# A change to a kernel

A Trainium2 kernel in Tile for eight cores. Each change is traced through the code before it is run; then its result is given, and at the end why.

## The inputs

From the reference program:

~~~python
kernel_name = 'mk_perceiver_d1_seqx_r4_af3934'
~~~

The reference program's inputs, by name, type and shape, before any split over the cores:

~~~text
x: bfloat16 [1, 128, 256]
ctx_1024: bfloat16 [1, 12544, 256]
L0_xattn_Wqkv: bfloat16 [768, 256]
L0_xattn_Wout: bfloat16 [256, 256]
L0_xattn_b_out: bfloat16 [256]
L0_xattn_Wgate: bfloat16 [256, 256]
L0_xattn_b_gate: bfloat16 [256]
L0_xattn_gamma: bfloat16 [256]
L0_xattn_beta: bfloat16 [256]
L0_attn_wq: bfloat16 [256, 256]
L0_attn_wk: bfloat16 [256, 256]
L0_attn_wv: bfloat16 [256, 256]
L0_attn_wo: bfloat16 [256, 256]
L0_attn_gq: bfloat16 [256]
L0_attn_gk: bfloat16 [256]
L0_attn_gv: bfloat16 [256]
L0_attn_go: bfloat16 [256]
L0_ffn_w1: bfloat16 [1024, 256]
L0_ffn_b1: bfloat16 [1024]
L0_ffn_w2: bfloat16 [256, 1024]
L0_ffn_b2: bfloat16 [256]
~~~

## The kernel

This version passes the check below. Parts that the changes do not touch are left out, as marked.

~~~python
import math
import numpy as np
import ml_dtypes
import concourse.bass as bass
import concourse.tile as tile
from concourse import mybir
BF = mybir.dt.bfloat16
F16 = mybir.dt.float16
F32 = mybir.dt.float32
A = mybir.AluOpType
F = mybir.ActivationFunctionType
AX = mybir.AxisListType
G8 = [list(range(8))]
NK = 1568
NT = 12
MAGIC = 1536.0
MAN = {mybir.EngineType.PE, mybir.EngineType.Activation, mybir.EngineType.DVE, mybir.EngineType.Pool}
def input_shard_spec():
    return {}
def _tables():
    b = ml_dtypes.bfloat16
    inv = 1.0 / 10000.0 ** (np.arange(0, 16, 2) / 16.0)
    p = np.arange(128)
    loc = np.stack([(t // 6) * 768 + p * 6 + t % 6 for t in range(NT)], 1)
    loct = np.arange(NT * 128, NK)
    def cs(k):
        ang = k[..., None] * inv
        c, s = np.cos(ang), np.sin(ang)
        return np.concatenate([s, s, c, c], -1)
    def hat(k, nb):
        pos = (k + 0.5) / 98.0 - 0.5
        j0 = np.floor(pos)
        n0 = (j0 + 1).astype(int) - nb
        h = np.zeros(k.shape + (16,))
        np.put_along_axis(h, n0[..., None], (1.0 - (pos - j0))[..., None], -1)
        np.put_along_axis(h, n0[..., None] + 1, (pos - j0)[..., None], -1)
        return h
    pf = p.astype(np.float32)
    d = np.abs(pf[None, :] - pf[:, None])
    b128 = np.exp(-d * 0.1) - d * 0.05
    core = np.zeros((8, 128, 448))
    for c in range(8):
        core[c, :, 0:384] = cs(NK * c + loc).reshape(128, 384)
        core[c, 0:32, 384:416] = cs(NK * c + loct)
        for g in range(2):
            idx = np.clip(16 * c - 1 + 8 * g + np.arange(16), 0, 127)
            core[c, :, 416 + 16 * g:432 + 16 * g] = b128[idx].T
    cst = np.zeros((128, C_END), np.uint16)
    def put(o, v):
        v = np.ascontiguousarray(v).view(np.uint16)
        cst[:v.shape[0], o:o + v.shape[1]] = v
    put(C_IDB, np.eye(128).astype(b))
    put(C_IDH, np.eye(128).astype(np.float16))
    angq = p[:, None] * inv[None, :]
    cq, sq = np.cos(angq) * 0.25, np.sin(angq) * 0.25
    put(C_RQ, np.concatenate([cq, cq, -sq, sq], 1).astype(np.float32))
    h12 = np.stack([hat(loc[:, t], 8 * (t // 6)) for t in range(NT)], 1)
    put(C_HAT, h12.reshape(128, 192).astype(np.float16))
    put(C_HTT, hat(loct, 8).astype(np.float16))
    pm = np.zeros((128, 2), np.float32)
    pm[(p // 16) % 2 == 0, 0] = 1.0
    pm[(p // 16) % 2 == 1, 1] = 1.0
    put(C_PM, pm)
    put(C_CM, np.where(p[:, None] > p[None, :], -30000.0, 0.0).astype(b))
    sel = np.zeros((8, 8, 128), np.float32)
    for i in range(8):
        sel[i, i] = 1.0
    return dict(core=core.reshape(1024, 448).astype(np.float16), cst=cst, sel=sel.reshape(8, 1024).astype(b))
C_IDB, C_IDH, C_RQ, C_HAT, C_HTT, C_PM, C_CM, C_END = 0, 128, 256, 320, 512, 528, 532, 660
def kernel(tc, ins, outs):
    nc = tc.nc
    T = {k: nc.inline_tensor(v, name="tab_" + k) for k, v in _tables().items()}
    V, S, P, PE = nc.vector, nc.scalar, nc.gpsimd, nc.tensor
    pid = nc.sync.partition_id()
    with (
        tc.sbuf_pool(name="cst", bufs=1) as cp,
        tc.sbuf_pool(name="wrk", bufs=2) as wp,
        tc.psum_pool(name="ps", bufs=1) as pp,
    ):
        ctr = [0]
        def ct(shape, dt, name):
            return cp.tile(shape, dt, name=name)
        def bank():
            ctr[0] += 1
            return pp.tile([128, 512], F32, name=f"bk{ctr[0]}", tag="bk", bufs=3)
        def spair():
            ctr[0] += 1
            return pp.tile([128, 2, 512], F32, name=f"sp{ctr[0]}", tag="sp", bufs=2)
        ctx = ins["ctx_1024"][0]
        x_sb = ct([128, 256], BF, "x_sb")
        cst = ct([128, C_END], mybir.dt.uint16, "cst")
        wqkv = ct([128, 6, 256], BF, "wqkv")
        cx = ct([128, NT, 256], BF, "cx")
        cxt = ct([32, 256], BF, "cxt")
        core = ct([128, 448], F16, "core")
        gb = ct([128, 2, 2], BF, "gb")
        w4 = ct([128, 4, 2, 256], BF, "w4")
        wout = ct([128, 2, 256], BF, "wout")
        wgate = ct([128, 2, 256], BF, "wgate")
        w1 = ct([128, 8, 256], BF, "w1")
        w2 = ct([128, 2, 1024], BF, "w2")
        b1 = ct([8, 128], BF, "b1")
        b2 = ct([1, 256], BF, "b2")
        bout = ct([1, 256], BF, "bout")
# ... lines 105 to 107 left out
        sel = ct([8, 1024], BF, "sel")
        ident = cst[:, C_IDB:C_IDB + 128].bitcast(BF)
        identh = cst[:, C_IDH:C_IDH + 128].bitcast(F16)
        ropeq = cst[:, C_RQ:C_RQ + 64].bitcast(F32)
        hat = cst[:, C_HAT:C_HAT + 192].bitcast(F16).rearrange("p (t n) -> p t n", n=16)
        hatt = cst[0:32, C_HTT:C_HTT + 16].bitcast(F16)
        pm = cst[:, C_PM:C_PM + 4].bitcast(F32)
        cm = cst[:, C_CM:C_CM + 128].bitcast(BF)
        cs = core[:, 0:384].rearrange("p (t s d) -> p t s d", s=2, d=16)
        cst_t = core[0:32, 384:416].rearrange("p (s d) -> p s d", s=2)
        bq = core[:, 416:448].rearrange("p (g n) -> p g n", g=2)
        gam, bet = gb[:, 0], gb[:, 1]
        def cload(eng, t0, n):
            g, o = t0 // 6, t0 % 6
            eng.dma_start(out=cx[:, t0:t0 + n], in_=ctx[bass.ds(pid * NK + 768 * g, 768), :].rearrange("(p t) c -> p t c", t=6)[:, o:o + n])
        nc.scalar.dma_start(out=x_sb[:], in_=ins["x"][0])
        nc.scalar.dma_start(out=cst[:], in_=T["cst"][:, :])
        nc.scalar.dma_start(out=wqkv[:], in_=ins["L0_xattn_Wqkv"][:, :].rearrange("(t p) c -> p t c", p=128))
        cload(nc.sync, 0, 2)
        nc.sync.dma_start(out=gb[:, 0], in_=ins["L0_xattn_gamma"][:].rearrange("(t p) -> p t", p=128))
        nc.sync.dma_start(out=gb[:, 1], in_=ins["L0_xattn_beta"][:].rearrange("(t p) -> p t", p=128))
        nc.sync.dma_start(out=core[:], in_=T["core"][bass.ds(pid * 128, 128), :])
        cload(nc.sync, 2, 4)
        cload(nc.sync, 6, 6)
        nc.sync.dma_start(out=cxt[:], in_=ctx[bass.ds(pid * NK + NT * 128, 32), :])
        nc.sync.dma_start(out=wout[:], in_=ins["L0_xattn_Wout"][:, :].rearrange("(t p) c -> p t c", p=128))
        nc.sync.dma_start(out=wgate[:], in_=ins["L0_xattn_Wgate"][:, :].rearrange("(t p) c -> p t c", p=128))
        nc.sync.dma_start(out=boutc[:], in_=ins["L0_xattn_b_out"][:].rearrange("(t p) -> p t", p=128))
        nc.sync.dma_start(out=bout[:], in_=ins["L0_xattn_b_out"][:].rearrange("(o p) -> o p", o=1))
        nc.sync.dma_start(out=bgate[:], in_=ins["L0_xattn_b_gate"][:].rearrange("(o p) -> o p", o=1))
        for m, n in enumerate(("wq", "wk", "wv", "wo")):
            nc.sync.dma_start(out=w4[:, m], in_=ins["L0_attn_" + n][:, :].rearrange("(t p) c -> p t c", p=128))
        nc.sync.dma_start(out=w1[:], in_=ins["L0_ffn_w1"][:, :].rearrange("(t p) c -> p t c", p=128))
        nc.sync.dma_start(out=w2[:], in_=ins["L0_ffn_w2"][:, :].rearrange("(t p) c -> p t c", p=128))
        for m, n in enumerate(("gq", "gk", "gv", "go")):
            nc.sync.dma_start(out=gqkvo[:, m], in_=ins["L0_attn_" + n][:].rearrange("(o p) -> o p", o=1).broadcast_to([128, 256]))
        nc.sync.dma_start(out=sel[:], in_=T["sel"][:, :])
        nc.sync.dma_start(out=b1[:], in_=ins["L0_ffn_b1"][:].rearrange("(t p) -> t p", p=128))
        nc.sync.dma_start(out=b2[:], in_=ins["L0_ffn_b2"][:].rearrange("(o p) -> o p", o=1))
        nhalf = ct([128, 4], F32, "nhalf")
        P.memset(nhalf[:], -0.5)
# ... lines 149 to 152 left out
        def rsqrt(out, in_, n):
            P.tensor_tensor(out=out, in0=in_, in1=nhalf[:, :n][:in_.shape[0]], op=A.pow)
        def transp(out, in_):
            k = in_.shape[0]
            PE.transpose(out, in_, ident[:k, :k])
        woT = ct([128, 2, 512], BF, "woT")
        brow = ct([1, 512], BF, "brow")
        wgT = ct([128, 2, 256], BF, "wgT")
        w4T = ct([128, 4, 2, 256], BF, "w4T")
        s127 = ct([128, 4], F32, "s127")
        w1T = ct([128, 2, 8, 128], BF, "w1T")
        w2T = ct([128, 8, 256], BF, "w2T")
        invs = ct([128, 4], F32, "invs")
        asum = ct([128, 4], F32, "asum")
        sw = ct([128, 4], F32, "sw")
        al1 = ct([128, 8], F32, "al1")
        al2 = ct([128, 2], F32, "al2")
        bw1 = ct([128, 8, 256], BF, "bw1")
        bw2 = ct([128, 2, 1024], BF, "bw2")
        fill_s, fill_e = {}, {}
        hold = {}
        def at(t, where, fn, *args):
            where.setdefault(t, []).append(lambda: fn(*args))
        def q1():
            V.tensor_copy(qd[:, 1, :, 0:16], qd[:, 0, :, 0:16])
        def resid():
            V.tensor_scalar(rxh[:], rx[:, 1:2], 0.5, None, op0=A.mult)
            V.tensor_scalar(resh[:], x_sb[:], mvx[:, 0:1], rxh[:], op0=A.subtract, op1=A.mult)
            P.tensor_tensor(out=xres[:], in0=x_sb[:], in1=resh[:], op=A.add)
        def out_a():
            pt = hold["oa"] = bank()[:].bitcast(BF)
            for c2 in range(2):
                for o2 in range(2):
                    transp(pt[:, c2 * 256 + o2 * 128:][:, :128], wout[:, o2, c2 * 128:(c2 + 1) * 128])
                    transp(pt[:, 512 + c2 * 256 + o2 * 128:][:, :128], wgate[:, o2, c2 * 128:(c2 + 1) * 128])
        def out_b():
            pt = hold["oa"]
            V.tensor_scalar(woT[:, :, 0:256], pt[:, 0:512].rearrange("p (a b) -> p a b", a=2), 0.5, None, op0=A.mult)
            V.tensor_copy(wgT[:].rearrange("p a b -> p (a b)"), pt[:, 512:1024])
        def out_c():
            pg = hold["oc"] = bank()
            for c2 in range(2):
                for o2 in range(2):
                    PE.matmul(pg[:, c2 * 256:(c2 + 1) * 256], lhsT=wout[:, o2, c2 * 128:(c2 + 1) * 128], rhs=wgT[:, o2], start=(o2 == 0), stop=(o2 == 1))
        def out_d():
            V.tensor_copy(woT[:, :, 256:512], hold["oc"][:].rearrange("p (a b) -> p a b", a=2))
        def out_e():
            pb = hold["oe"] = bank()
            for o2 in range(2):
                PE.matmul(pb[0:1, 0:256], lhsT=boutc[:, o2:o2 + 1], rhs=wgT[:, o2], start=(o2 == 0), stop=(o2 == 1))
        def out_f():
            V.tensor_scalar(brow[:, 0:256], bout[:], 0.5, None, op0=A.mult)
            V.tensor_tensor(out=brow[:, 256:512], in0=hold["oe"][0:1, 0:256], in1=bgate[:], op=A.add)
        def sc_m(m):
            V.tensor_reduce(asum[:, m:m + 1], w4[:, m].rearrange("p t c -> p (t c)"), axis=AX.X, op=A.add, apply_absolute_value=True)
        def sc_a():
            pb = hold["sc"] = bank()
            PE.matmul(pb[:, 0:4], lhsT=onesf[:], rhs=asum[:], start=True, stop=True)
        def sc_b():
            V.tensor_scalar(sw[:], hold["sc"][:, 0:4], 1.0 / 65536.0, 1e-5, op0=A.mult, op1=A.max)
            V.reciprocal(invs[:], sw[:])
            V.tensor_scalar(s127[:], sw[:], 1.0 / 127.0, None, op0=A.mult)
            V.tensor_scalar(s127[:, 0:1], s127[:, 0:1], 0.25, None, op0=A.mult)
        def te_a(m):
            t1 = hold["t1", m] = wp.tile([128, 512], F16, name="tq1")
            P.tensor_scalar(t1[:], w4[:, m].rearrange("p t c -> p (t c)"), invs[:, m:m + 1], MAGIC, op0=A.mult, op1=A.add)
        def te_b(m):
            t2 = wp.tile([128, 512], F16, name="tq2")
            V.tensor_scalar(t2[:], hold["t1", m][:], MAGIC + 1.0, MAGIC - 1.0, op0=A.min, op1=A.max)
            t3 = hold["t3", m] = wp.tile([128, 512], BF, name="tq3")
            V.tensor_scalar(t3[:], t2[:], MAGIC, None, op0=A.subtract)
        def te_c(m):
            pt = hold["tc", m] = bank()[:].bitcast(BF)
            for c2 in range(2):
                for o2 in range(2):
                    transp(pt[:, c2 * 256 + o2 * 128:][:, :128], hold["t3", m][:, o2 * 256 + c2 * 128:][:, :128])
        def te_d(m):
            V.tensor_copy(w4T[:, m].rearrange("p a b -> p (a b)"), hold["tc", m][:, 0:512])
        def f1_r(t):
            V.tensor_reduce(al1[:, t:t + 1], w1[:, t], axis=AX.X, op=A.add, apply_absolute_value=True)
        def f1_s(hf):
            sl = slice(4 * hf, 4 * hf + 4)
            S.activation(bw1[:, sl], w1[:, sl], F.Sign)
        def f1_m(hf):
            for t in range(4 * hf, 4 * hf + 4):
                V.tensor_scalar(bw1[:, t], bw1[:, t], al1[:, t:t + 1], 1.0 / 256.0, op0=A.mult, op1=A.mult)
        def f1_t(hf):
            for c2 in range(2):
                pt = bank()[:].bitcast(BF)
                for t in range(4):
                    transp(pt[:, t * 128:(t + 1) * 128], bw1[:, 4 * hf + t, c2 * 128:(c2 + 1) * 128])
                dst = w1T[:, c2, 4 * hf:4 * hf + 4].rearrange("p a b -> p (a b)")
                (V.tensor_copy if c2 else S.copy)(dst, pt[:, 0:512])
        def f2_r(d2):
            V.tensor_reduce(al2[:, d2:d2 + 1], w2[:, d2], axis=AX.X, op=A.add, apply_absolute_value=True)
        def f2_s(d2):
            S.activation(bw2[:, d2], w2[:, d2], F.Sign)
        def f2_m(d2):
            V.tensor_scalar(bw2[:, d2], bw2[:, d2], al2[:, d2:d2 + 1], 1.0 / 1024.0, op0=A.mult, op1=A.mult)
        def f2_t(d2):
            for h2 in range(2):
                pt = bank()[:].bitcast(BF)
                for t in range(4):
                    transp(pt[:, t * 128:(t + 1) * 128], bw2[:, d2, (4 * h2 + t) * 128:(4 * h2 + t + 1) * 128])
                (V.tensor_copy if h2 else S.copy)(w2T[:, 4 * h2:4 * h2 + 4, d2 * 128:(d2 + 1) * 128], pt[:, 0:512].rearrange("p (a b) -> p a b", a=4))
        at(0, fill_e, q1)
        at(1, fill_e, lambda: mkqt(1))
        at(2, fill_e, resid)
        at(2, fill_e, out_a)
        at(3, fill_s, out_b)
        at(3, fill_e, out_c)
        at(4, fill_s, out_d)
        at(4, fill_e, out_e)
        at(5, fill_s, out_f)
        for m in range(4):
            at(3 + m, fill_e, sc_m, m)
            at(8 + m, fill_s, te_a, m)
            at(9 + m, fill_s, te_b, m)
            at(9 + m, fill_e, te_c, m)
            at(10 + m, fill_s, te_d, m)
        at(7, fill_e, sc_a)
        at(8, fill_s, sc_b)
        fill_s[8] = fill_s[8][-1:] + fill_s[8][:-1]
        for t in range(8):
            at(6 + t // 2, fill_e, f1_r, t)
        at(10, fill_e, f2_r, 0)
        at(12, fill_e, f2_r, 1)
        for hf in range(2):
            at(99, fill_e, f1_s, hf)
        for hf in range(2):
            at(99, fill_e, f1_m, hf)
            at(99, fill_e, f1_t, hf)
            at(99, fill_e, f2_s, hf)
        for d2 in range(2):
            at(99, fill_e, f2_m, d2)
            at(99, fill_e, f2_t, d2)
        def transph(out, in_):
            k = in_.shape[0]
            PE.transpose(out, in_, identh[:k, :k])
        def stats(dst, src, np_=128):
            st = wp.tile([128, 6], F32, name="st", bufs=6)
            V.bn_stats(st[:np_], src)
            V.bn_aggr(dst, st[:np_])
        kd = ct([128, NT, 16, 32], F16, "kd")
        kdt = ct([32, 16, 32], F16, "kdt")
        wkv = ct([128, 2, 768], BF, "wkv")
        wqT = ct([128, 2, 256], BF, "wqT")
        qd = ct([128, 2, 16, 32], F16, "qd")
        QT = ct([128, 2, 4, 128], F16, "QT")
        O = pp.tile([128, 272], F32, name="O", tag="O", bufs=1)
        mvs, rrs, nms, xns, pts, xTs, KTs, VVs, kps, pbs = {}, {}, {}, {}, {}, {}, {}, {}, {}, {}
        def nkeys(t):
            return 32 if t == NT else 128
        def tiles_of(u):
            return [NT] if u == 6 else [2 * u, 2 * u + 1]
        def xin(t):
            return cxt[:] if t == NT else cx[:, t]
        def st_stats(t):
            u, n = t // 2, nkeys(t)
            if t % 2 == 0:
                mvs[u] = wp.tile([128, 2, 2], F32, name="mv", bufs=4)
            stats(mvs[u][:n, t % 2], xin(t), n)
            if t % 2 == 1 or t == NT:
                w = len(tiles_of(u))
                va = wp.tile([128, 2], F32, name="va", bufs=4)
                V.tensor_scalar(va[:n, :w], mvs[u][:n, :w, 1], 1e-5, None, op0=A.add)
                rrs[u] = wp.tile([128, 2], F32, name="rr", bufs=4)
                rsqrt(rrs[u][:n, :w], va[:n, :w], w)
        def st_nm(u):
            n, w = nkeys(2 * u), len(tiles_of(u))
            nms[u] = wp.tile([128, 2], F32, name="nm", bufs=4)
            V.scalar_tensor_tensor(nms[u][:n, :w], in0=mvs[u][:n, :w, 0], scalar=-1.0, in1=rrs[u][:n, :w], op0=A.mult, op1=A.mult)
        def st_norm(u, eng):
            n = nkeys(2 * u)
            xns[u] = wp.tile([128, 2, 256], BF, name="xn", bufs=3)
            for j, t in enumerate(tiles_of(u)):
                if eng is V:
                    V.tensor_scalar(xns[u][:n, j], xin(t), mvs[u][:n, j, 0:1], rrs[u][:n, j:j + 1], op0=A.subtract, op1=A.mult)
                else:
                    P.tensor_scalar(xns[u][:n, j], xin(t), rrs[u][:n, j:j + 1], nms[u][:n, j:j + 1], op0=A.mult, op1=A.add)
        def st_lnt(u):
            n = nkeys(2 * u)
            pts[u] = bank()[:].bitcast(BF)
            for c2 in range(2):
                for j in range(len(tiles_of(u))):
                    transp(pts[u][:, c2 * 256 + j * n:][:, :n], xns[u][:n, j, c2 * 128:(c2 + 1) * 128])
        def st_xT(u):
            w = nkeys(2 * u) * len(tiles_of(u))
            xTs[u] = wp.tile([128, 2, 256], BF, name="xT", bufs=3)
            for c2 in range(2):
                V.tensor_scalar(xTs[u][:, c2, :w], pts[u][:, c2 * 256:][:, :w], gamf[:, c2:c2 + 1], betf[:, c2:c2 + 1], op0=A.mult, op1=A.add)
        def st_k(t):
            u, j, n = t // 2, t % 2, nkeys(t)
            kp = kps[t] = bank()
            for c2 in range(2):
                PE.matmul(kp[:n, :], lhsT=xTs[u][:, c2, j * 128:j * 128 + n], rhs=wkv[:, c2, 0:512], start=(c2 == 0), stop=(c2 == 1))
        def st_rope(t):
            n = nkeys(t)
            pr = wp.tile([128, 2, 16, 16], F16, name="pr", bufs=3)
            tab = (cst_t if t == NT else cs[:, t]).unsqueeze(2).broadcast_to([n, 2, 16, 16])
            V.tensor_tensor(out=pr[:n], in0=kps[t][:n, :].rearrange("p (s h d) -> p s h d", s=2, d=16), in1=tab, op=A.mult)
            dst = kdt[:, :, 0:16] if t == NT else kd[:, t, :, 0:16]
            (V if t < 2 else P).tensor_tensor(out=dst, in0=pr[:n, 0], in1=pr[:n, 1], op=A.add)
        def st_v(t):
            u, j = t // 2, t % 2
            vp = bank()
            if t == NT:
                for g in range(4):
                    for c2 in range(2):
                        PE.matmul(vp[32 * g:32 * g + 32, 0:64], lhsT=xTs[u][:, c2, 0:32], rhs=wkv[:, c2, 512 + 64 * g:576 + 64 * g], start=(c2 == 0), stop=(c2 == 1))
                for g in range(4):
                    S.copy(VT[32 * g:32 * g + 32, 4 * g:4 * g + 4, 0:16], vp[32 * g:32 * g + 32, 0:64].rearrange("p (h d) -> p h d", d=16))
                return
            for c2 in range(2):
                PE.matmul(vp[:, 0:256], lhsT=xTs[u][:, c2, j * 128:(j + 1) * 128], rhs=wkv[:, c2, 512:768], start=(c2 == 0), stop=(c2 == 1))
            S.copy(VV[:, t % 4, :, 0:16], vp[:, 0:256].rearrange("p (h d) -> p h d", d=16))
        def st_kt(t):
            n = nkeys(t)
            pt = bank()[:].bitcast(F16)
            src = kdt if t == NT else kd[:, t]
            for g in range(4):
                transph(pt[:, g * n:(g + 1) * n], src[:, 4 * g:4 * g + 4].rearrange("p h d -> p (h d)"))
            KTs[t] = wp.tile([128, 4, 128], F16, name="KT", bufs=3)
            V.tensor_copy(KTs[t][:, :, 0:n], pt[:, 0:4 * n].rearrange("p (g k) -> p g k", g=4))
        def st_s(t):
            gi = min(t // 6, 1)
            pbs[t] = []
            for ch in range(2):
# ... lines 381 to 388 left out
                pb = wp.tile([128, 2, 512], BF, name="pb", bufs=4)
# ... lines 390 to 392 left out
        def st_pv(t):
            for ch in range(2):
                pb = pbs[t][ch]
                if t == NT:
                    for b in range(2):
                        i = 2 * ch + b
                        PE.matmul(O[:].rearrange("p (g i d) -> p g i d", g=4, i=4)[:, :, i], lhsT=pb[:, b, 0:128], rhs=VT[:].rearrange("p (g i) d -> p g i d", i=4)[:, :, i], start=False, stop=(i == 3))
                    continue
                for g in range(4):
                    for b in range(2):
                        h = 4 * g + 2 * ch + b
                        PE.matmul(O[:, h * 17:h * 17 + 17], lhsT=pb[:, b, g * 128:(g + 1) * 128], rhs=VV[:, t % 4, h, :], start=(t + ch + g + b == 0), stop=False)
        VV = ct([128, 4, 16, 17], BF, "VV")
        VT = ct([128, 16, 17], BF, "VT")
        dmy = ct([1, 2], F32, "dmy")
        gamf = ct([128, 2], F32, "gamf")
        betf = ct([128, 2], F32, "betf")
        with tc.manual_schedule(engines=MAN):
            S.activation(dmy[:, 0:1], nhalf[0:1, 0:1], F.Exp)
            wrm = ct([128, 512], BF, "wrm")
            V.memset(wrm[:], 0.0)
            P.memset(VV[:, :, :, 16:17], 1.0)
            P.memset(VT[:], 0.0)
            V2 = ct([128, 16, 17], BF, "V2")
            P.memset(V2[:, :, 16:17], 1.0)
            for g in range(4):
                P.memset(VT[32 * g:32 * g + 32, 4 * g:4 * g + 4, 16:17], 1.0)
            def warm(n):
                for _ in range(n):
                    PE.matmul(wbank[:], lhsT=wrm[:, 0:128], rhs=wrm[:], start=True, stop=True)
            wbank = bank()
            warm(9)
            mvx = ct([128, 2], F32, "mvx")
            vv = ct([128, 2], F32, "vv")
            rx = ct([128, 2], F32, "rx")
            rxh = ct([128, 1], F32, "rxh")
            xq = ct([128, 256], BF, "xq")
            resh = ct([128, 256], F32, "resh")
            xres = ct([128, 256], F32, "xres")
            xqT = ct([128, 2, 128], BF, "xqT")
            stats(mvx[:], x_sb[:])
            V.tensor_scalar(vv[:, 0:1], mvx[:, 1:2], 1.0 + 1e-5, 1e-10, op0=A.mult, op1=A.add)
            V.tensor_scalar(vv[:, 1:2], mvx[:, 1:2], 1e-5, None, op0=A.add)
            rsqrt(rx[:], vv[:], 2)
            V.tensor_copy(gamf[:], gam)
            V.tensor_copy(betf[:], bet)
            V.tensor_scalar(xq[:], x_sb[:], mvx[:, 0:1], rx[:, 0:1], op0=A.subtract, op1=A.mult)
            ptq = bank()[:].bitcast(BF)
            for c2 in range(2):
                transp(ptq[:, c2 * 128:(c2 + 1) * 128], xq[:, c2 * 128:(c2 + 1) * 128])
            for c2 in range(2):
                V.tensor_scalar(xqT[:, c2], ptq[:, c2 * 128:(c2 + 1) * 128], gamf[:, c2:c2 + 1], betf[:, c2:c2 + 1], op0=A.mult, op1=A.add)
            st_stats(0)
            st_stats(1)
            for t in (0, 1):
                P.tensor_copy(kd[:, t, :, 16:32], hat[:, t].unsqueeze(1).broadcast_to([128, 16, 16]))
            for g in range(2):
                P.tensor_copy(qd[:, g, :, 16:32], bq[:, g].unsqueeze(1).broadcast_to([128, 16, 16]))
            for c2 in range(2):
                pt = bank()[:].bitcast(BF)
                for m in range(6):
                    transp(pt[:, m * 128:(m + 1) * 128], wqkv[:, m, c2 * 128:(c2 + 1) * 128])
                kt = pt[:, 256:512].rearrange("p (h d) -> p h d", d=16)
                k2 = wkv[:, c2, 0:256].rearrange("p (h d) -> p h d", d=16)
                S.copy(wqT[:, c2], pt[:, 0:256])
                V.tensor_copy(wkv[:, c2, 256:768], pt[:, 256:768])
                S.activation(k2[:, :, 0:8], kt[:, :, 8:16], F.Copy, scale=-1.0)
                S.copy(k2[:, :, 8:16], kt[:, :, 0:8])
            st_norm(0, V)
            qp = bank()
            for c2 in range(2):
                PE.matmul(qp[:, 0:256], lhsT=xqT[:, c2], rhs=wqT[:, c2], start=(c2 == 0), stop=(c2 == 1))
            qs = ct([128, 16, 16], F32, "qs")
            S.copy(qs[:].rearrange("p h d -> p (h d)"), qp[:, 0:256])
            st_lnt(0)
            ra = ct([128, 16, 16], F32, "ra")
            rb = ct([128, 16, 16], F32, "rb")
            P.tensor_tensor(out=ra[:], in0=qs[:], in1=ropeq[:, 0:16].unsqueeze(1).broadcast_to([128, 16, 16]), op=A.mult)
            P.tensor_tensor(out=rb[:, :, 0:8], in0=qs[:, :, 8:16], in1=ropeq[:, 16:24].unsqueeze(1).broadcast_to([128, 16, 8]), op=A.mult)
            P.tensor_tensor(out=rb[:, :, 8:16], in0=qs[:, :, 0:8], in1=ropeq[:, 24:32].unsqueeze(1).broadcast_to([128, 16, 8]), op=A.mult)
            P.tensor_tensor(out=qd[:, 0, :, 0:16], in0=ra[:], in1=rb[:], op=A.add)
# ... lines 474 to 480 left out
            def mkqt(g):
                pt = bank()[:].bitcast(F16)
                for i in range(4):
                    transph(pt[:, i * 128:(i + 1) * 128], qd[:, g, 4 * i:4 * i + 4].rearrange("p h d -> p (h d)"))
                (V.tensor_copy if g else S.copy)(QT[:, g].rearrange("p g q -> p (g q)"), pt[:, 0:512])
            mkqt(0)
            st_kt(0)
            st_norm(1, V)
            st_lnt(1)
            st_xT(1)
            st_k(2)
            for t in (2, 3, 4, 5):
                P.tensor_copy(kd[:, t, :, 16:32], hat[:, t].unsqueeze(1).broadcast_to([128, 16, 16]))
            st_stats(4)
            st_stats(5)
            st_rope(2)
            st_nm(2)
            st_norm(2, P)
            st_stats(6)
            for t in range(NT + 2):
                for fn in fill_s.get(t, []):
                    fn()
                if t <= NT:
                    st_s(t)
                    if t == 0:
                        st_v(0)
                        st_v(1)
                if t >= 1:
                    st_pv(t - 1)
                if t + 1 <= NT:
                    st_kt(t + 1)
                if t % 2 == 1 and (t + 3) // 2 <= 6:
                    st_xT((t + 3) // 2)
                if t % 2 == 1 and (t + 5) // 2 <= 6:
                    st_nm((t + 5) // 2)
                    st_norm((t + 5) // 2, P)
                if t + 3 <= NT:
                    st_k(t + 3)
                    st_rope(t + 3)
                if t + 2 <= NT:
                    st_v(t + 2)
                if t % 2 == 0 and (t + 4) // 2 <= 6:
                    st_lnt((t + 4) // 2)
                if t + 7 <= NT:
                    st_stats(t + 7)
                if t + 6 < NT:
                    P.tensor_copy(kd[:, t + 6, :, 16:32], hat[:, t + 6].unsqueeze(1).broadcast_to([128, 16, 16]))
                if t + 6 == NT:
                    P.tensor_copy(kdt[:, :, 16:32], hatt.unsqueeze(1).broadcast_to([32, 16, 16]))
                for fn in fill_e.get(t, []):
                    fn()
            mine = ct([128, 272], BF, "mine")
            V.tensor_copy(mine[:], O[:])
            every = ct([128, 8, 272], BF, "every")
            with tc.collective(replica_groups=G8, shared_outs=[every[:]], sems=1) as cc:
                (recv,) = cc.sems
                inc = cc.remote_dma_broadcast_einops(every[:], mine[:], remote_sem=recv, repeat="R p f -> S p R f")
                cc.wait_inc(recv, inc, acquire=[every[:]])
            for fn in fill_e[99]:
                fn()
            os_ = bank()
            for r in range(8):
                PE.matmul(os_[:, 0:272], lhsT=ident, rhs=every[:, r], start=(r == 0), stop=(r == 7))
            oh = os_[:, 0:272].rearrange("p (h d) -> p h d", d=17)
            rl = ct([128, 16], F32, "rl")
            V.reciprocal(rl[:], oh[:, :, 16])
            att = ct([128, 16, 16], BF, "att")
            V.tensor_tensor(out=att[:], in0=oh[:, :, 0:16], in1=rl[:].unsqueeze(2).broadcast_to([128, 16, 16]), op=A.mult)
            attf = att[:].rearrange("p h d -> p (h d)")
            pt = bank()[:].bitcast(BF)
            for c2 in range(2):
                transp(pt[:, c2 * 128:(c2 + 1) * 128], attf[:, c2 * 128:(c2 + 1) * 128])
# ... lines 553 to 614 left out
            O2 = pp.tile([128, 272], F32, name="O2", tag="O", bufs=1)
            first = True
            for ch in range(2):
# ... lines 618 to 624 left out
                pb = wp.tile([128, 2, 512], BF, name="pb", bufs=4)
# ... lines 626 to 669 left out
            for c2 in range(2):
                transp(pt[:, c2 * 128:(c2 + 1) * 128], xf[:, c2 * 128:(c2 + 1) * 128])
            xfT = ct([128, 2, 128], BF, "xfT")
            V.tensor_copy(xfT[:].rearrange("p a b -> p (a b)"), pt[:, 0:256])
            hp = spair()
            hT = ct([128, 8, 128], BF, "hT")
            for b in range(2):
                PE.matmul(hp[:, b], lhsT=b1[:], rhs=sel[:, b * 512:(b + 1) * 512], start=True, stop=False)
                for t in range(4):
                    for c2 in range(2):
                        PE.matmul(hp[:, b, t * 128:(t + 1) * 128], lhsT=w1T[:, c2, 4 * b + t], rhs=xfT[:, c2], start=False, stop=(t == 3 and c2 == 1))
                S.activation(hT[:, 4 * b:4 * b + 4].rearrange("p a b -> p (a b)"), hp[:, b], F.Gelu)
            pf = bank()
            PE.matmul(pf[:, 0:256], lhsT=ones1[:], rhs=b2[:], start=True, stop=False)
            for t in range(8):
                PE.matmul(pf[:, 0:256], lhsT=hT[:, t], rhs=w2T[:, t], start=False, stop=(t == 7))
            ob = ct([128, 256], BF, "ob")
            V.tensor_tensor(out=ob[:], in0=pf[:, 0:256], in1=x2[:], op=A.add)
            nc.sync.dma_start(out=outs[0][0], in_=ob[:])
~~~

## The check

Each version is built for the chip and then run in the instruction-level simulator with its race detector on. The run must end, and the outputs must be finite and agree with the reference within bounds. A version can fail by a data race, a semaphore race, a deadlock, NaN or inf, wrong values, a read of memory that it has not written, or a refusal by the build. The simulator fills memory that was never written with NaN and refuses most reads of bytes that still belong to an earlier tile. Tile gives a tile its slot at its first write; tiles of one tag take their slots in the order in which the code first writes them, while other ready work may be reordered; a deadlock over slots is found when the kernel is built.

## Change 1, to the kernel above

~~~diff
--- before.py
+++ after.py
@@ -16,7 +16,8 @@
 MAGIC = 1536.0
 MAN = {mybir.EngineType.PE, mybir.EngineType.Activation, mybir.EngineType.DVE, mybir.EngineType.Pool}
 def input_shard_spec():
-    return {}
+    e8 = ("core_a", "core_b", "hbm")
+    return {n: (e8, None) for n in ("L0_attn_wq", "L0_attn_wk", "L0_attn_wv", "L0_attn_wo", "L0_ffn_w1", "L0_ffn_w2")}
 def _tables():
     b = ml_dtypes.bfloat16
     inv = 1.0 / 10000.0 ** (np.arange(0, 16, 2) / 16.0)
@@ -62,11 +63,15 @@
     pm[(p // 16) % 2 == 1, 1] = 1.0
     put(C_PM, pm)
     put(C_CM, np.where(p[:, None] > p[None, :], -30000.0, 0.0).astype(b))
+    pm4 = np.zeros((128, 4), np.float32)
+    pm4[p, p // 32] = 1.0
+    put(C_PM4, pm4)
+    put(C_B4, (p[:, None] // 4 == p[None, :] // 4).astype(np.float32))
     sel = np.zeros((8, 8, 128), np.float32)
     for i in range(8):
         sel[i, i] = 1.0
     return dict(core=core.reshape(1024, 448).astype(np.float16), cst=cst, sel=sel.reshape(8, 1024).astype(b))
-C_IDB, C_IDH, C_RQ, C_HAT, C_HTT, C_PM, C_CM, C_END = 0, 128, 256, 320, 512, 528, 532, 660
+C_IDB, C_IDH, C_RQ, C_HAT, C_HTT, C_PM, C_CM, C_PM4, C_B4, C_END = 0, 128, 256, 320, 512, 528, 532, 660, 668, 924
 def kernel(tc, ins, outs):
     nc = tc.nc
     T = {k: nc.inline_tensor(v, name="tab_" + k) for k, v in _tables().items()}
@@ -94,11 +99,11 @@
         cxt = ct([32, 256], BF, "cxt")
         core = ct([128, 448], F16, "core")
         gb = ct([128, 2, 2], BF, "gb")
-        w4 = ct([128, 4, 2, 256], BF, "w4")
+        w4s = ct([128, 256], BF, "w4s")
         wout = ct([128, 2, 256], BF, "wout")
         wgate = ct([128, 2, 256], BF, "wgate")
-        w1 = ct([128, 8, 256], BF, "w1")
-        w2 = ct([128, 2, 1024], BF, "w2")
+        w1s = ct([128, 256], BF, "w1s")
+        w2s = ct([128, 256], BF, "w2s")
         b1 = ct([8, 128], BF, "b1")
         b2 = ct([1, 256], BF, "b2")
         bout = ct([1, 256], BF, "bout")
@@ -113,6 +118,8 @@
         hatt = cst[0:32, C_HTT:C_HTT + 16].bitcast(F16)
         pm = cst[:, C_PM:C_PM + 4].bitcast(F32)
         cm = cst[:, C_CM:C_CM + 128].bitcast(BF)
+        pm4 = cst[:, C_PM4:C_PM4 + 8].bitcast(F32)
+        blk4 = cst[:, C_B4:C_B4 + 256].bitcast(F32)
         cs = core[:, 0:384].rearrange("p (t s d) -> p t s d", s=2, d=16)
         cst_t = core[0:32, 384:416].rearrange("p (s d) -> p s d", s=2)
         bq = core[:, 416:448].rearrange("p (g n) -> p g n", g=2)
@@ -128,6 +135,10 @@
         nc.sync.dma_start(out=gb[:, 1], in_=ins["L0_xattn_beta"][:].rearrange("(t p) -> p t", p=128))
         nc.sync.dma_start(out=core[:], in_=T["core"][bass.ds(pid * 128, 128), :])
         cload(nc.sync, 2, 4)
+        nc.sync.dma_start(out=w1s[:], in_=ins["L0_ffn_w1"][:, :])
+        nc.sync.dma_start(out=w2s[:], in_=ins["L0_ffn_w2"][:, :].rearrange("d (q c) -> (d q) c", q=4))
+        for m, n in enumerate(("wq", "wk", "wv", "wo")):
+            nc.sync.dma_start(out=w4s[32 * m:32 * m + 32], in_=ins["L0_attn_" + n][:, :])
         cload(nc.sync, 6, 6)
         nc.sync.dma_start(out=cxt[:], in_=ctx[bass.ds(pid * NK + NT * 128, 32), :])
         nc.sync.dma_start(out=wout[:], in_=ins["L0_xattn_Wout"][:, :].rearrange("(t p) c -> p t c", p=128))
@@ -135,10 +146,6 @@
         nc.sync.dma_start(out=boutc[:], in_=ins["L0_xattn_b_out"][:].rearrange("(t p) -> p t", p=128))
         nc.sync.dma_start(out=bout[:], in_=ins["L0_xattn_b_out"][:].rearrange("(o p) -> o p", o=1))
         nc.sync.dma_start(out=bgate[:], in_=ins["L0_xattn_b_gate"][:].rearrange("(o p) -> o p", o=1))
-        for m, n in enumerate(("wq", "wk", "wv", "wo")):
-            nc.sync.dma_start(out=w4[:, m], in_=ins["L0_attn_" + n][:, :].rearrange("(t p) c -> p t c", p=128))
-        nc.sync.dma_start(out=w1[:], in_=ins["L0_ffn_w1"][:, :].rearrange("(t p) c -> p t c", p=128))
-        nc.sync.dma_start(out=w2[:], in_=ins["L0_ffn_w2"][:, :].rearrange("(t p) c -> p t c", p=128))
         for m, n in enumerate(("gq", "gk", "gv", "go")):
             nc.sync.dma_start(out=gqkvo[:, m], in_=ins["L0_attn_" + n][:].rearrange("(o p) -> o p", o=1).broadcast_to([128, 256]))
         nc.sync.dma_start(out=sel[:], in_=T["sel"][:, :])
@@ -160,15 +167,14 @@
         wgT = ct([128, 2, 256], BF, "wgT")
         w4T = ct([128, 4, 2, 256], BF, "w4T")
         s127 = ct([128, 4], F32, "s127")
-        w1T = ct([128, 2, 8, 128], BF, "w1T")
-        w2T = ct([128, 8, 256], BF, "w2T")
         invs = ct([128, 4], F32, "invs")
         asum = ct([128, 4], F32, "asum")
         sw = ct([128, 4], F32, "sw")
-        al1 = ct([128, 8], F32, "al1")
-        al2 = ct([128, 2], F32, "al2")
-        bw1 = ct([128, 8, 256], BF, "bw1")
-        bw2 = ct([128, 2, 1024], BF, "bw2")
+        wa = ct([128, 4], F32, "wa")
+        sg = ct([128, 2, 256], BF, "sg")
+        bw = ct([128, 2, 256], BF, "bw")
+        pay = ct([128, 770], BF, "pay")
+        tq = ct([128, 4, 512], F16, "tq")
         fill_s, fill_e = {}, {}
         hold = {}
         def at(t, where, fn, *args):
@@ -203,9 +209,37 @@
         def out_f():
             V.tensor_scalar(brow[:, 0:256], bout[:], 0.5, None, op0=A.mult)
             V.tensor_tensor(out=brow[:, 256:512], in0=hold["oe"][0:1, 0:256], in1=bgate[:], op=A.add)
-        def sc_m(m):
-            V.tensor_reduce(asum[:, m:m + 1], w4[:, m].rearrange("p t c -> p (t c)"), axis=AX.X, op=A.add, apply_absolute_value=True)
+        def w_a():
+            V.tensor_reduce(wa[:, 0:1], w1s[:], axis=AX.X, op=A.add, apply_absolute_value=True)
+            V.tensor_reduce(wa[:, 1:2], w2s[:], axis=AX.X, op=A.add, apply_absolute_value=True)
+            S.activation(sg[:, 0], w1s[:], F.Sign)
+            S.activation(sg[:, 1], w2s[:], F.Sign)
+        def w_b():
+            V.tensor_reduce(pay[:, 768:770].bitcast(F32), w4s[:], axis=AX.X, op=A.add, apply_absolute_value=True)
+            pb = hold["wb"] = bank()
+            PE.matmul(pb[:, 0:1], lhsT=blk4, rhs=wa[:, 1:2], start=True, stop=True)
+        def w_c():
+            V.tensor_scalar(wa[:, 2:3], hold["wb"][:, 0:1], 1.0 / 1024.0, None, op0=A.mult)
+            V.tensor_scalar(bw[:, 0], sg[:, 0], wa[:, 0:1], 1.0 / 256.0, op0=A.mult, op1=A.mult)
+            V.tensor_scalar(bw[:, 1], sg[:, 1], wa[:, 2:3], None, op0=A.mult)
+        def w_d():
+            pt = hold["wd"] = bank()[:].bitcast(BF)
+            for c2 in range(2):
+                transp(pt[:, c2 * 128:(c2 + 1) * 128], bw[:, 0, c2 * 128:(c2 + 1) * 128])
+                transp(pt[:, 256 + c2 * 128:][:, :128], bw[:, 1, c2 * 128:(c2 + 1) * 128])
+                transp(pt[:, 512 + c2 * 128:][:, :128], w4s[:, c2 * 128:(c2 + 1) * 128])
+        def w_e():
+            pt = hold["wd"]
+            V.tensor_copy(pay[:, 0:256], pt[:, 0:256])
+            V.tensor_copy(pay[:, 256:512].rearrange("p (q c d) -> p c q d", q=4, c=2), pt[:, 256:512].rearrange("p (c d q) -> p c q d", c=2, q=4))
+            V.tensor_copy(pay[:, 512:768].rearrange("p (m c o) -> p c m o", m=4, c=2), pt[:, 512:768].rearrange("p (c m o) -> p c m o", c=2, m=4))
+        def w_send():
+            hold["inc"] = cc.remote_dma_broadcast_einops(ev[:], pay[:], remote_sem=sem_w, repeat="R p f -> S p R f")
+        def w_wait():
+            cc.wait_inc(sem_w, hold["inc"], acquire=[ev[:]])
         def sc_a():
+            V.tensor_reduce(wa[:, 3:4], ev[:, :, 768:770].bitcast(F32).rearrange("p r f -> p (r f)"), axis=AX.X, op=A.add)
+            V.tensor_scalar(asum[:], pm4, wa[:, 3:4], None, op0=A.mult)
             pb = hold["sc"] = bank()
             PE.matmul(pb[:, 0:4], lhsT=onesf[:], rhs=asum[:], start=True, stop=True)
         def sc_b():
@@ -214,78 +248,31 @@
             V.tensor_scalar(s127[:], sw[:], 1.0 / 127.0, None, op0=A.mult)
             V.tensor_scalar(s127[:, 0:1], s127[:, 0:1], 0.25, None, op0=A.mult)
         def te_a(m):
-            t1 = hold["t1", m] = wp.tile([128, 512], F16, name="tq1")
-            P.tensor_scalar(t1[:], w4[:, m].rearrange("p t c -> p (t c)"), invs[:, m:m + 1], MAGIC, op0=A.mult, op1=A.add)
+            P.tensor_scalar(tq[:, m].rearrange("p (r f) -> p r f", r=8), ev[:, :, 512 + 64 * m:576 + 64 * m], invs[:, m:m + 1], MAGIC, op0=A.mult, op1=A.add)
         def te_b(m):
-            t2 = wp.tile([128, 512], F16, name="tq2")
-            V.tensor_scalar(t2[:], hold["t1", m][:], MAGIC + 1.0, MAGIC - 1.0, op0=A.min, op1=A.max)
-            t3 = hold["t3", m] = wp.tile([128, 512], BF, name="tq3")
-            V.tensor_scalar(t3[:], t2[:], MAGIC, None, op0=A.subtract)
-        def te_c(m):
-            pt = hold["tc", m] = bank()[:].bitcast(BF)
-            for c2 in range(2):
-                for o2 in range(2):
-                    transp(pt[:, c2 * 256 + o2 * 128:][:, :128], hold["t3", m][:, o2 * 256 + c2 * 128:][:, :128])
-        def te_d(m):
-            V.tensor_copy(w4T[:, m].rearrange("p a b -> p (a b)"), hold["tc", m][:, 0:512])
-        def f1_r(t):
-            V.tensor_reduce(al1[:, t:t + 1], w1[:, t], axis=AX.X, op=A.add, apply_absolute_value=True)
-        def f1_s(hf):
-            sl = slice(4 * hf, 4 * hf + 4)
-            S.activation(bw1[:, sl], w1[:, sl], F.Sign)
-        def f1_m(hf):
-            for t in range(4 * hf, 4 * hf + 4):
-                V.tensor_scalar(bw1[:, t], bw1[:, t], al1[:, t:t + 1], 1.0 / 256.0, op0=A.mult, op1=A.mult)
-        def f1_t(hf):
-            for c2 in range(2):
-                pt = bank()[:].bitcast(BF)
-                for t in range(4):
-                    transp(pt[:, t * 128:(t + 1) * 128], bw1[:, 4 * hf + t, c2 * 128:(c2 + 1) * 128])
-                dst = w1T[:, c2, 4 * hf:4 * hf + 4].rearrange("p a b -> p (a b)")
-                (V.tensor_copy if c2 else S.copy)(dst, pt[:, 0:512])
-        def f2_r(d2):
-            V.tensor_reduce(al2[:, d2:d2 + 1], w2[:, d2], axis=AX.X, op=A.add, apply_absolute_value=True)
-        def f2_s(d2):
-            S.activation(bw2[:, d2], w2[:, d2], F.Sign)
-        def f2_m(d2):
-            V.tensor_scalar(bw2[:, d2], bw2[:, d2], al2[:, d2:d2 + 1], 1.0 / 1024.0, op0=A.mult, op1=A.mult)
-        def f2_t(d2):
-            for h2 in range(2):
-                pt = bank()[:].bitcast(BF)
-                for t in range(4):
-                    transp(pt[:, t * 128:(t + 1) * 128], bw2[:, d2, (4 * h2 + t) * 128:(4 * h2 + t + 1) * 128])
-                (V.tensor_copy if h2 else S.copy)(w2T[:, 4 * h2:4 * h2 + 4, d2 * 128:(d2 + 1) * 128], pt[:, 0:512].rearrange("p (a b) -> p a b", a=4))
+            V.tensor_scalar(tq[:, m], tq[:, m], MAGIC + 1.0, MAGIC - 1.0, op0=A.min, op1=A.max)
+            V.tensor_scalar(w4T[:, m].rearrange("p c (r o) -> p r c o", r=8), tq[:, m].rearrange("p (r c o) -> p r c o", r=8, c=2), MAGIC, None, op0=A.subtract)
+        at(0, fill_e, w_a)
+        at(1, fill_e, w_b)
+        at(2, fill_s, w_c)
+        at(2, fill_e, w_d)
+        at(3, fill_s, w_e)
+        at(3, fill_e, w_send)
         at(0, fill_e, q1)
         at(1, fill_e, lambda: mkqt(1))
-        at(2, fill_e, resid)
-        at(2, fill_e, out_a)
-        at(3, fill_s, out_b)
-        at(3, fill_e, out_c)
-        at(4, fill_s, out_d)
-        at(4, fill_e, out_e)
-        at(5, fill_s, out_f)
-        for m in range(4):
-            at(3 + m, fill_e, sc_m, m)
-            at(8 + m, fill_s, te_a, m)
-            at(9 + m, fill_s, te_b, m)
-            at(9 + m, fill_e, te_c, m)
-            at(10 + m, fill_s, te_d, m)
+        at(7, fill_e, resid)
+        at(3, fill_e, out_a)
+        at(4, fill_s, out_b)
+        at(4, fill_e, out_c)
+        at(5, fill_s, out_d)
+        at(5, fill_e, out_e)
+        at(6, fill_s, out_f)
+        at(7, fill_s, w_wait)
         at(7, fill_e, sc_a)
         at(8, fill_s, sc_b)
-        fill_s[8] = fill_s[8][-1:] + fill_s[8][:-1]
-        for t in range(8):
-            at(6 + t // 2, fill_e, f1_r, t)
-        at(10, fill_e, f2_r, 0)
-        at(12, fill_e, f2_r, 1)
-        for hf in range(2):
-            at(99, fill_e, f1_s, hf)
-        for hf in range(2):
-            at(99, fill_e, f1_m, hf)
-            at(99, fill_e, f1_t, hf)
-            at(99, fill_e, f2_s, hf)
-        for d2 in range(2):
-            at(99, fill_e, f2_m, d2)
-            at(99, fill_e, f2_t, d2)
+        for m in range(4):
+            at(8 + m, fill_e, te_a, m)
+            at(9 + m, fill_e, te_b, m)
         def transph(out, in_):
             k = in_.shape[0]
             PE.transpose(out, in_, identh[:k, :k])
@@ -407,7 +394,10 @@
         dmy = ct([1, 2], F32, "dmy")
         gamf = ct([128, 2], F32, "gamf")
         betf = ct([128, 2], F32, "betf")
-        with tc.manual_schedule(engines=MAN):
+        ev = ct([128, 8, 770], BF, "ev")
+        every = ct([128, 8, 272], BF, "every")
+        with tc.collective(replica_groups=G8, shared_outs=[ev[:], every[:]], sems=2) as cc, tc.manual_schedule(engines=MAN):
+            sem_w, recv = cc.sems
             S.activation(dmy[:, 0:1], nhalf[0:1, 0:1], F.Exp)
             wrm = ct([128, 512], BF, "wrm")
             V.memset(wrm[:], 0.0)
@@ -417,10 +407,17 @@
             P.memset(V2[:, :, 16:17], 1.0)
             for g in range(4):
                 P.memset(VT[32 * g:32 * g + 32, 4 * g:4 * g + 4, 16:17], 1.0)
+            def hats(t0, t1):
+                for t in range(t0, t1):
+                    if t == NT:
+                        S.copy(kdt[:, :, 16:32], hatt.unsqueeze(1).broadcast_to([32, 16, 16]))
+                    else:
+                        S.copy(kd[:, t, :, 16:32], hat[:, t].unsqueeze(1).broadcast_to([128, 16, 16]))
             def warm(n):
                 for _ in range(n):
-                    PE.matmul(wbank[:], lhsT=wrm[:, 0:128], rhs=wrm[:], start=True, stop=True)
-            wbank = bank()
+                    PE.matmul(wbank, lhsT=wrm[:, 0:128], rhs=wrm[:], start=True, stop=True)
+            wbank = spair()[:, 0]
+            wsp = spair()
             warm(9)
             mvx = ct([128, 2], F32, "mvx")
             vv = ct([128, 2], F32, "vv")
@@ -434,22 +431,22 @@
             V.tensor_scalar(vv[:, 0:1], mvx[:, 1:2], 1.0 + 1e-5, 1e-10, op0=A.mult, op1=A.add)
             V.tensor_scalar(vv[:, 1:2], mvx[:, 1:2], 1e-5, None, op0=A.add)
             rsqrt(rx[:], vv[:], 2)
+            V.tensor_scalar(xq[:], x_sb[:], mvx[:, 0:1], rx[:, 0:1], op0=A.subtract, op1=A.mult)
+            st_stats(0)
+            st_stats(1)
             V.tensor_copy(gamf[:], gam)
             V.tensor_copy(betf[:], bet)
-            V.tensor_scalar(xq[:], x_sb[:], mvx[:, 0:1], rx[:, 0:1], op0=A.subtract, op1=A.mult)
             ptq = bank()[:].bitcast(BF)
             for c2 in range(2):
                 transp(ptq[:, c2 * 128:(c2 + 1) * 128], xq[:, c2 * 128:(c2 + 1) * 128])
             for c2 in range(2):
                 V.tensor_scalar(xqT[:, c2], ptq[:, c2 * 128:(c2 + 1) * 128], gamf[:, c2:c2 + 1], betf[:, c2:c2 + 1], op0=A.mult, op1=A.add)
-            st_stats(0)
-            st_stats(1)
-            for t in (0, 1):
-                P.tensor_copy(kd[:, t, :, 16:32], hat[:, t].unsqueeze(1).broadcast_to([128, 16, 16]))
+            st_norm(0, V)
+            hats(0, 4)
             for g in range(2):
                 P.tensor_copy(qd[:, g, :, 16:32], bq[:, g].unsqueeze(1).broadcast_to([128, 16, 16]))
             for c2 in range(2):
-                pt = bank()[:].bitcast(BF)
+                pt = wsp[:, c2].bitcast(BF)
                 for m in range(6):
                     transp(pt[:, m * 128:(m + 1) * 128], wqkv[:, m, c2 * 128:(c2 + 1) * 128])
                 kt = pt[:, 256:512].rearrange("p (h d) -> p h d", d=16)
@@ -458,7 +455,6 @@
                 V.tensor_copy(wkv[:, c2, 256:768], pt[:, 256:768])
                 S.activation(k2[:, :, 0:8], kt[:, :, 8:16], F.Copy, scale=-1.0)
                 S.copy(k2[:, :, 8:16], kt[:, :, 0:8])
-            st_norm(0, V)
             qp = bank()
             for c2 in range(2):
                 PE.matmul(qp[:, 0:256], lhsT=xqT[:, c2], rhs=wqT[:, c2], start=(c2 == 0), stop=(c2 == 1))
@@ -489,8 +485,7 @@
             st_lnt(1)
             st_xT(1)
             st_k(2)
-            for t in (2, 3, 4, 5):
-                P.tensor_copy(kd[:, t, :, 16:32], hat[:, t].unsqueeze(1).broadcast_to([128, 16, 16]))
+            hats(4, NT + 1)
             st_stats(4)
             st_stats(5)
             st_rope(2)
@@ -507,10 +502,10 @@
                         st_v(1)
                 if t >= 1:
                     st_pv(t - 1)
+                if t % 2 == 1 and (t + 3) // 2 <= 6:
+                    st_xT((t + 3) // 2)
                 if t + 1 <= NT:
                     st_kt(t + 1)
-                if t % 2 == 1 and (t + 3) // 2 <= 6:
-                    st_xT((t + 3) // 2)
                 if t % 2 == 1 and (t + 5) // 2 <= 6:
                     st_nm((t + 5) // 2)
                     st_norm((t + 5) // 2, P)
@@ -523,21 +518,14 @@
                     st_lnt((t + 4) // 2)
                 if t + 7 <= NT:
                     st_stats(t + 7)
-                if t + 6 < NT:
-                    P.tensor_copy(kd[:, t + 6, :, 16:32], hat[:, t + 6].unsqueeze(1).broadcast_to([128, 16, 16]))
-                if t + 6 == NT:
-                    P.tensor_copy(kdt[:, :, 16:32], hatt.unsqueeze(1).broadcast_to([32, 16, 16]))
                 for fn in fill_e.get(t, []):
                     fn()
             mine = ct([128, 272], BF, "mine")
             V.tensor_copy(mine[:], O[:])
-            every = ct([128, 8, 272], BF, "every")
-            with tc.collective(replica_groups=G8, shared_outs=[every[:]], sems=1) as cc:
-                (recv,) = cc.sems
-                inc = cc.remote_dma_broadcast_einops(every[:], mine[:], remote_sem=recv, repeat="R p f -> S p R f")
-                cc.wait_inc(recv, inc, acquire=[every[:]])
-            for fn in fill_e[99]:
+            inc = cc.remote_dma_broadcast_einops(every[:], mine[:], remote_sem=recv, repeat="R p f -> S p R f")
+            for fn in fill_e.get(99, []):
                 fn()
+            cc.wait_inc(recv, inc, acquire=[every[:]])
             os_ = bank()
             for r in range(8):
                 PE.matmul(os_[:, 0:272], lhsT=ident, rhs=every[:, r], start=(r == 0), stop=(r == 7))
@@ -677,12 +665,12 @@
                 PE.matmul(hp[:, b], lhsT=b1[:], rhs=sel[:, b * 512:(b + 1) * 512], start=True, stop=False)
                 for t in range(4):
                     for c2 in range(2):
-                        PE.matmul(hp[:, b, t * 128:(t + 1) * 128], lhsT=w1T[:, c2, 4 * b + t], rhs=xfT[:, c2], start=False, stop=(t == 3 and c2 == 1))
+                        PE.matmul(hp[:, b, t * 128:(t + 1) * 128], lhsT=ev[:, 4 * b + t, c2 * 128:(c2 + 1) * 128], rhs=xfT[:, c2], start=False, stop=(t == 3 and c2 == 1))
                 S.activation(hT[:, 4 * b:4 * b + 4].rearrange("p a b -> p (a b)"), hp[:, b], F.Gelu)
             pf = bank()
             PE.matmul(pf[:, 0:256], lhsT=ones1[:], rhs=b2[:], start=True, stop=False)
             for t in range(8):
-                PE.matmul(pf[:, 0:256], lhsT=hT[:, t], rhs=w2T[:, t], start=False, stop=(t == 7))
+                PE.matmul(pf[:, 0:256], lhsT=hT[:, t], rhs=ev[:, :, 256 + 32 * t:288 + 32 * t], start=False, stop=(t == 7))
             ob = ct([128, 256], BF, "ob")
             V.tensor_tensor(out=ob[:], in0=pf[:, 0:256], in1=x2[:], op=A.add)
             nc.sync.dma_start(out=outs[0][0], in_=ob[:])
~~~

### Trace

**Step 1. Hunks in order.**
- `input_shard_spec` shards six weights on dim 0 over three axes.
- `_tables` adds `C_PM4` and `C_B4`; `C_END` becomes 924.
- `w4`, `w1`, `w2` become `w4s`, `w1s`, `w2s`, each [128,256], with their loads moved earlier.
- `w1T`, `w2T`, `al1`, `al2`, `bw1`, `bw2` go; `wa`, `sg`, `bw`, `pay`, `tq` come.
- Fill functions `w_a`..`w_e`, `w_send`, `w_wait` are added, `sc_a` and `te_*` reworked, `f1_*` and `f2_*` removed, and the slot table is renumbered.
- The collective now opens around the manual schedule, with `ev` and `every` and two semaphores.
- `hats` moves the hat copies from Pool to ScalarE.
- `wbank` and the `wqkv` transposes move from tag `bk` to tag `sp`.
- `st_stats(0)`, `st_stats(1)`, `st_norm(0, V)` and `st_xT` move earlier.
- The second wait follows `fill_e[99]`; the FFN matmuls read `ev`.

**Step 2. Table offsets.** `pm4` is 4 fp32, so 8 uint16 at 660..667. `blk4` is 128 fp32, so 256 at 668..923. The byte starts 1320 and 1336 are multiples of 4, as the Trainium skill's SBUF page asks of an fp32 operand.

**Step 3. Shard shapes.** Split by eight, wq is [32,256], four of which fill `w4s[32 * m:32 * m + 32]`. w1 is [128,256]. w2 is [32,1024], and `"d (q c) -> (d q) c"` with q=4 gives [128,256]. Does the shard order equal the order of R in `ev`? This matters for w1, whose tile r meets rows of `b1`. The axis tuple names the split, but no printed line maps it to `pid`; `hbm` last is consistent with core pairs varying fastest. This stays a residual doubt.

**Step 4. w1 path.** Core r holds rows 128r..128r+127, which was tile t=r of `"(t p) c -> p t c"`. `w_a` sums each row; `w_c` multiplies signs by the sum and 1/256, as `f1_m` did. `w_d` puts half c2 at columns c2*128. The consumer takes `ev[:, 4 * b + t, c2 * 128:(c2 + 1) * 128]`: for b=1, t=3 it is core 7, rows 896..1023. The old `w1T[:, c2, 7]` held the same.

**Step 5. w2 path.** Partition 4d+q holds a quarter row. `blk4` joins p//4, so each partition gets the full row's sum, scaled by 1/1024. After transposition the column is 4d+q, read as `"p (c d q) -> p c q d"` and stored at 256+(2q+c)*32+d. Hidden block t=2q+c2 is therefore 256+32t. For t=0, core 0, it is 256..287; for t=7, core 7, it is 480..511. Iterating r then d gives output column 32r+d, as needed. `rhs` is [128,8,32] against a flat 256-column output: 256 elements on each side. Whether the builder demands equal ranks is not visible in the printed lines.

**Step 6. w4 path.** Partition 32m+o transposes to column c*128+32m+o, stored at 512+64m+32c+o. `te_a` gathers 8×64 into `tq[:, m]` as (r c o); `te_b` writes `w4T` as `"p c (r o) -> p r c o"`, so output row 32r+o matches the old o2*128+p. fp16 rounding at 1536 has step 1, unchanged. The in-place clamp has identical input and output patterns, so no partial overlap arises.

**Step 7. Scale sum.** `pay[:, 768:770].bitcast(F32)` starts at byte 1536; rows of `ev` step 1540 bytes, 385 fp32. Both are whole words. The reduction output is fp32. Summing r gives each (m,o) partition's total; `pm4` selects m, and `onesf` sums the partitions: 65536 values, matching `1.0 / 65536.0`. The flattened `(r f)` has f=1, leaving one dimension of step 385.

**Step 8. Uninitialised bytes in `pay`?** Columns 0:256, 256:512 and 512:768 are written by `w_e`, 768:770 by `w_b` at t=1, all before `w_send` at t=3. Nothing writes `pay` later, so the outgoing DMA has no later writer to fear.

**Step 9. Semaphores.** `sem_w, recv = cc.sems` gives each broadcast its own semaphore, so increments cannot be mixed. `w_wait` at t=7 `fill_s` acquires `ev` before `sc_a` at t=7 `fill_e`, `te_a` at 8..11 and the FFN. The removed inner block's wait on `every` remains, before `os_`. Could wait and send form a ring? Every core sends at t=3 without needing `ev`, and waits at t=7. No core writes `ev` or `every` locally.

**Step 10. `bk` slots, three.** Pre-loop, `wbank` and the two `wqkv` banks leave the tag. Loop, t=1: `w_b` holds one, `mkqt(1)` takes and drains another; `w_c` at t=2 drains the first. t=2: `st_lnt(3)` holds one, `w_d` a second. At t=3 `w_e` drains `w_d`'s and `st_xT(3)` drains the other, before `st_kt(4)` needs a slot. t=4 holds pts and `oc`; t=5 `out_d` and `st_xT(4)` free both. At t=7 only `sc` is held, until `sc_b` at 8. Under rotation too, the tile three back is always already drained in program order.

**Step 11. `sp` slots, two.** `wbank` is first written in `warm(9)`, then `wsp` by the transposes: two slots, four banks. With `bk` 3 and `O` 1 the total is 8. `st_s(0)` takes the third pair after `wsp` has been copied out. st_s is partly left out, and so are any further `warm` calls. `wsp[:, 0]` and `wsp[:, 1]` are separate banks. V and S both read one bank, and concurrent reads would raise an error by the Trainium skill's PSUM page; Tile serializes same-bank engine pairs.

**Step 12. Moved reads.** `st_norm(0, V)` needs `mvs[0]` and `rrs[0]`, made in `st_stats(0)` and `st_stats(1)` just above. `gamf` is still copied before `xqT`. `hats(0, 4)` and `hats(4, NT + 1)` cover tiles 0..12 including `kdt`, each before its `st_kt`. `resid` at t=7 reads single-slot tiles never rewritten.

**Step 13. Operands.** Pool touches only SBUF: `ev`, `tq`, `invs`. Each VectorE instruction has at most one PSUM tensor. `fill_e.get(99, [])` covers the empty slot. SBUF use falls: seven 4 KiB tiles leave and `ev` is about 12 KiB.

**Step 14. Weighing.** No printed line yields a fault. The riskiest access is the peers' writes into `ev` against its readers, closed by `cc.wait_inc(sem_w, hold["inc"], acquire=[ev[:]])`. What remains is the shard order, which would give wrong values, and the 3-D `rhs`, which the build might refuse. The forecast is that the version passes.

Verdict before the run: it passes the check (chance of passing: 73 in 100).

### Result

The version produced NaN or inf.

~~~text
concourse.bass_interp.WorkerFailure: Worker process crashed during simulation: 2 (exit code 1)
Worker 2 raised bass_rust.NonfiniteError: pay_169 has 1 nan elements, 0.0010146103896103895%
~~~

## Trying a fix

Worker 2 reports one NaN in `pay_169`. The printed 0.00101461 percent is 1 of 98560, which is 128 × 770, so the whole bf16 tile `pay` was judged, as `w_send` reads it. The message names no column. Columns 0:768 hold weights that `w_e` copies. In `w_b`, however, the change stores an fp32 sum through `pay[:, 768:770].bitcast(F32)`. Column 768 is then the low mantissa half of that sum, arbitrary bits; as bf16, 254 of 65536 patterns are NaN, about 0.5 expected in 128 partitions. Step 7 checked only alignment. The repair can send the sum as finite bf16 values without losing the scale's precision: a rounded high part and its remainder, added again in `sc_a`. This keeps the payload's width. `cst` is uint16, so its fp32 views are no such case.

~~~diff
--- before.py
+++ after.py
@@ -176,4 +176,5 @@
         pay = ct([128, 770], BF, "pay")
         tq = ct([128, 4, 512], F16, "tq")
+        wsh = ct([128, 9], F32, "wsh")
         fill_s, fill_e = {}, {}
         hold = {}
@@ -216,5 +217,7 @@
             S.activation(sg[:, 1], w2s[:], F.Sign)
         def w_b():
-            V.tensor_reduce(pay[:, 768:770].bitcast(F32), w4s[:], axis=AX.X, op=A.add, apply_absolute_value=True)
+            V.tensor_reduce(wsh[:, 8:9], w4s[:], axis=AX.X, op=A.add, apply_absolute_value=True)
+            V.tensor_copy(pay[:, 768:769], wsh[:, 8:9])
+            V.tensor_tensor(out=pay[:, 769:770], in0=wsh[:, 8:9], in1=pay[:, 768:769], op=A.subtract)
             pb = hold["wb"] = bank()
             PE.matmul(pb[:, 0:1], lhsT=blk4, rhs=wa[:, 1:2], start=True, stop=True)
@@ -239,5 +242,6 @@
             cc.wait_inc(sem_w, hold["inc"], acquire=[ev[:]])
         def sc_a():
-            V.tensor_reduce(wa[:, 3:4], ev[:, :, 768:770].bitcast(F32).rearrange("p r f -> p (r f)"), axis=AX.X, op=A.add)
+            V.tensor_tensor(out=wsh[:, 0:8], in0=ev[:, :, 768], in1=ev[:, :, 769], op=A.add)
+            V.tensor_reduce(wa[:, 3:4], wsh[:, 0:8], axis=AX.X, op=A.add)
             V.tensor_scalar(asum[:], pm4, wa[:, 3:4], None, op0=A.mult)
             pb = hold["sc"] = bank()
~~~

Columns 768 and 769 now hold two real bf16 numbers, finite whenever the sum is, so the send and the receivers meet no NaN pattern. Rounding the remainder leaves an error of about 2^-18 of one sum at most, small against the fp16 step that `te_a` rounds to. `wsh` holds 36 bytes per partition. The remaining risk lies behind the first fault: the shard order against R, or a race around `ev`, neither yet shown by a run. Chance of passing: 83 in 100.

The patched version passed the check.

The run shows no NaN report, and the shard order and three-dimensional `rhs` pass; the patched version was not run on a chip. The patch quiets the check's finding: each carried column is now a true bf16 value. It mends no fault that a chip would meet, since the fp32 bits would have been copied unchanged and read back as fp32. It gives up exact fp32 transport of the sum. No other printed place needs it. "as `w_send` reads it" is not shown, only likely. "Step 7 checked only alignment" is false: it also recounted the reduction. The bound "about 2^-18 of one sum at most" is too small by a factor of two: the remainder can be 2^-8 of the sum and its own rounding 2^-9 of that, so about 2^-17, still small.

## Why change 1 failed

The rule is that a tile's bytes are judged in the dtype they are scanned as, here bf16, and a bitcast at the write does not change that. The count shows a check in bf16; whether it goes by the tile's declared dtype or by that of the access, both bf16 here, is not shown. Before the change no fp32 value travelled in a bf16 tile: `asum` was fp32, filled locally by `sc_m`.

On a chip (not run) only the checker objects: source and destination share a dtype, and columns 768:770 are read only as fp32.

The trace in hindsight. Step 7 went wrong. It tested `pay[:, 768:770].bitcast(F32)` for alignment and width ("Both are whole words") and for the fp32 reader, and assumed that a bitcast settles how the bytes are judged. Step 8 asked whether the columns had been written, "all before `w_send` at t=3", and whether anything wrote them later. Neither read the two halves as the bf16 that `ct([128, 770], BF, "pay")` declares and `pay[:]` sends.

Step 9's "waits at t=7" is loose: `cc.wait_inc` without `block_collective` executes nothing, and this core's later accesses of `ev` wait, the first being in `sc_a`, also at t=7. Step 14's two leftover doubts, the shard order and the 3-D `rhs`, stand unchanged in the patched version, which passes, so neither was a fault. Its "No printed line yields a fault" was false: the reduction in `w_b` is such a line.

To carry over. When a change packs fp32 values, or other bits that are not numbers of the tile's dtype, into a floating-point tile through a bitcast and then moves the tile in that dtype, check whether any element can read as NaN or inf in it. For an fp32 sum in a bf16 tile, sending a bf16 high part and a bf16 remainder avoids the report, at the cost of a rounded remainder.
